# A change to a kernel

A Trainium2 kernel in raw Bass. Each change is traced through the code before it is run; then its result is given, and at the end why.

## The inputs

From the reference program:

~~~python
kernel_name = 'mk_seq_postln_d1_jaxref_r4_9dc92a'
_drawn_inputs = setup_inputs
def setup_inputs(seed: int=0):
    np.random.seed(seed)
    _w = jnp.asarray
    def _L0_attn_setup():
        import jax, jax.numpy as jnp
        import numpy as np
        D_MODEL = 256
        D_STATE = 64
        EXPAND = 2
        D_INNER = D_MODEL * EXPAND
        DT_RANK = 32
        B, L = (4, 1024)
        key = jax.random.key(seed)
        ks = jax.random.split(key, 8)
        s = lambda fan_in: 1.0 / np.sqrt(fan_in)
        return {'x': jax.random.normal(ks[0], (B, L, D_MODEL), dtype=jnp.float32), 'W_in': jax.random.uniform(ks[1], (2 * D_INNER, D_MODEL), minval=-s(D_MODEL), maxval=s(D_MODEL)), 'conv_w': jax.random.uniform(ks[2], (D_INNER, 1, 4), minval=-s(4), maxval=s(4)), 'conv_b': jax.random.uniform(ks[3], (D_INNER,), minval=-s(4), maxval=s(4)), 'W_x': jax.random.uniform(ks[4], (DT_RANK + 2 * D_STATE, D_INNER), minval=-s(D_INNER), maxval=s(D_INNER)), 'W_dt': jax.random.uniform(ks[5], (D_INNER, DT_RANK), minval=-s(DT_RANK), maxval=s(DT_RANK)), 'b_dt': jax.random.uniform(ks[6], (D_INNER,), minval=-s(DT_RANK), maxval=s(DT_RANK)), 'W_out': jax.random.uniform(ks[7], (D_MODEL, D_INNER), minval=-s(D_INNER), maxval=s(D_INNER))}
    _L0_attn_in = _L0_attn_setup()
    def _L0_ffn_setup():
        import jax, jax.numpy as jnp
        import numpy as np
        E = 16
        K = 4
        NG = 4
        TG = 2
        SCALE = 2.5
        NORM_TOPK = True
        H = 256
        I = 128
        SH_I = I * 2
        B, S = (2, 512)
        key = jax.random.key(seed)
        ks = jax.random.split(key, 9)
        def w(k, shape, fan_in):
            return jax.random.normal(k, shape, jnp.float32) * (1.0 / np.sqrt(fan_in))
        return {'hidden_states': jax.random.normal(ks[0], (B, S, H), jnp.float32), 'gate_w': w(ks[1], (E, H), H), 'gate_bias': jnp.zeros((E,), jnp.float32), 'Wg': w(ks[2], (E, I, H), H), 'Wu': w(ks[3], (E, I, H), H), 'Wd': w(ks[4], (E, H, I), I), 'Ws_g': w(ks[5], (SH_I, H), H), 'Ws_u': w(ks[6], (SH_I, H), H), 'Ws_d': w(ks[7], (H, SH_I), SH_I)}
    _L0_ffn_in = _L0_ffn_setup()
    _d = {'L0_attn_x': _L0_attn_in['x'], 'L0_attn_W_in': _L0_attn_in['W_in'], 'L0_attn_conv_w': _L0_attn_in['conv_w'], 'L0_attn_conv_b': _L0_attn_in['conv_b'], 'L0_attn_W_x': _L0_attn_in['W_x'], 'L0_attn_W_dt': _L0_attn_in['W_dt'], 'L0_attn_b_dt': _L0_attn_in['b_dt'], 'L0_attn_W_out': _L0_attn_in['W_out'], 'L0_ffn_gate_w': _L0_ffn_in['gate_w'], 'L0_ffn_gate_bias': _L0_ffn_in['gate_bias'], 'L0_ffn_Wg': _L0_ffn_in['Wg'], 'L0_ffn_Wu': _L0_ffn_in['Wu'], 'L0_ffn_Wd': _L0_ffn_in['Wd'], 'L0_ffn_Ws_g': _L0_ffn_in['Ws_g'], 'L0_ffn_Ws_u': _L0_ffn_in['Ws_u'], 'L0_ffn_Ws_d': _L0_ffn_in['Ws_d']}
    _x0 = _d['L0_attn_x']
    _d['L0_attn_x'] = jax.random.normal(jax.random.fold_in(jax.random.key(seed), 1), (2, 2048, 256), dtype=_x0.dtype)
    del _x0
    return _d
def setup_inputs(seed=0):
    import zlib
    import numpy as np
    out = dict(_drawn_inputs(seed))
    spreads = {'L0_ffn_gate_bias': (0.0, 0.1)}
    factors = {'L0_attn_W_x': 6.592, 'L0_attn_W_dt': 6.322, 'L0_attn_b_dt': 5.03}
    for name, (base, spread) in spreads.items():
        noise = np.random.default_rng([zlib.crc32(name.encode()), seed]).standard_normal(out[name].shape)
        drawn = base * np.exp(spread * noise) if base else spread * noise
        out[name] = jnp.asarray(drawn.astype(out[name].dtype))
    for name, factor in factors.items():
        out[name] = (out[name] * factor).astype(out[name].dtype)
    return out
~~~

## The kernel

This version passes the check below. Parts that the changes do not touch are left out, as marked.

~~~python
import concourse.bass as bass
from concourse import mybir
from contextlib import ExitStack
P = 128
F32 = mybir.dt.float32
F32R = mybir.dt.float32r
BF16 = mybir.dt.bfloat16
I32 = mybir.dt.int32
ALU = mybir.AluOpType
ACT = mybir.ActivationFunctionType
AX_X = mybir.AxisListType.X
EPS = 1e-5
SCALE = 2.5
TOP = 4
# ... lines 15 to 18 left out
EXP_MAX = 2.0 ** 60
def mamba_moe(nc, x_tok, x_T, w_in_T, conv_w, conv_b, w_x_T, w_dt_T, b_dt, w_out_T,
              gate_w_T, gate_bias, wg_T, wu_T, wd_T, ws_g_T, ws_u_T, ws_d_T, out, seq_len):
    N, D = x_tok.shape
    DI = w_in_T.shape[1] // 2
    R = w_dt_T.shape[0]
    TAPS = conv_w.shape[2]
    E, _, I = wg_T.shape
    SH = ws_d_T.shape[0]
    T = 512
    NT = N // T
    SUB = T // P
    KD, KI, KS = D // P, DI // P, SH // P
    NG = 4
    EG = E // NG
    ROW = D + 2 * E
# ... lines 35 to 40 left out
    HTILES = -(-(N // HALVES * TOP // P + E) // (SUB * RING)) * SUB * RING
    NTILES = HALVES * HTILES
    HALO = TAPS - 1
    x_buf = nc.dram_tensor("x_buf", (HALVES * HALF, ROW), F32).ap()
    y_buf = nc.dram_tensor("y_buf", (TOP * N, D), F32).ap()
    with ExitStack() as ctx:
# ... lines 47 to 50 left out
        psum = ctx.enter_context(nc.psum_tensor("psum", [P, 8, T], F32))
        res = sb("res", [P, N // P, D])
        ident = sb("ident", [P, P])
# ... lines 54 to 65 left out
        row, row_end = sb("row", [P, SUB, ROW]), sb("row_end", [P, SUB, ROW])
# ... lines 67 to 77 left out
        raw_d = sb("raw_d", [P, E, D], F32, p0)
        p1sb = lambda name, shape, dt=F32: sb(name, shape, dt, p0)
# ... lines 80 to 105 stand in the diff
        ones = p1sb("ones", [P, P], BF16)
        before = p1sb("before", [P, NG, NG])
        tok_row = p1sb("tok_row", [P, SUB])
        sg = p1sb("sg", [P, KS, T])
        sh = p1sb("sh", [P, KS, T])
# ... lines 111 to 125 left out
        pos8 = top8
# ... lines 127 to 132 stand in the diff
        t_hi, t_lo = ([p2sb(f"{n}{i}", [P, KD, T], F32R) for i in range(2)] for n in ("t_hi", "t_lo"))
        g_act = p2sb("g_act", [P, SUB, I])
# ... lines 135 to 137 left out
        assert 4 * KD * T + 2 * SUB * I + 2 * T + 2 * SUB * D == E * KD * 2 * I
        ew_d_lo = p2sb("ew_d_lo", [P, E, D], F32R)
# ... lines 140 to 159 stand in the diff
            tile_in0 tile_in1 tile_in2 tile_in3 t_mm t_h t_l gu_mm g_silu e_mul at_mm a_h a_l y_mm
# ... lines 161 to 171 left out
        def at_least(eng, name, n):
            if isinstance(n, int) and n <= 0:
                return
            eng.wait_ge(s[name], n)
# ... lines 176 to 179 left out
        NORM_STEPS = 4 + 3 * NEWTON
# ... lines 181 to 189 left out
        def is_first(j, u):
            return isinstance(j, int) and j == 0 and u == 0
        HQ, HB = HTILES // SUB, HTILES // SUB // RING
        NB = HALVES * HB
        HG = HT
# ... lines 195 to 214 left out
        def block_beside(j, u):
            first = isinstance(j, int) and j == NB - HG
# ... lines 217 to 234 left out
        def sum_of(g, i):
            return psum[:, 2 * (g - HG) + i // 2, (i % 2) * D:(i % 2 + 1) * D]
# ... lines 237 to 250 stand in the diff
        def _(sp_):
            sp_.dma_start(win_f, w_in_T.rearrange("(k p) n -> p k n", p=P)).then_inc(s["w_in_in"], 16)
            def load_x(t):
                at_least(sp_, "x_hi_done", t)
                at_least(sp_, "x_lo_done", t)
                sp_.dma_start(xT[:, :, :], x_T.rearrange("(k p) n -> p k n", p=P)[:, :, bass.ds(t * T, T)]) \
                   .then_inc(s["xT_in"], 16)
            def load_tok(t):
                at_least(sp_, "ln_in", 2 * t)
                sp_.dma_start(xtok, x_tok.rearrange("(n p) d -> p n d", p=P)[:, bass.ds(t * SUB, SUB), :]) \
                   .then_inc(s["xtok_in"], 16)
# ... lines 262 to 273 stand in the diff
            for i, w in enumerate((ws_g_T, ws_u_T)):
                sp_.dma_start(wsgu_f[:, :, i * SH:(i + 1) * SH],
                              w.rearrange("(k p) n -> p k n", p=P)).then_inc(s["w_sgu_in"], 16)
            sp_.dma_start(wsd[:, :, :], ws_d_T.rearrange("(k p) n -> p k n", p=P)).then_inc(s["w_sd_in"], 16)
# ... lines 278 to 303 left out
            at_least(sp_, "table_done", 2)
# ... lines 305 to 311 stand in the diff
                              [:, bass.ds(SUB * g + i, 1), :, :].squeeze(1)).then_inc(s[f"y_in{u}"], 16)
            def load_tiles(j, u):
                q, slot, turn, _ = quad(j, u)
# ... lines 315 to 320 stand in the diff
                       .then_inc(s[f"tile_in{slot}"], 16)
# ... lines 322 to 337 left out
        def _(pool):
# ... lines 339 to 357 left out
            nc.gpsimd.iota(tile_no[:, :], pattern=[[0, 1]], base=0, channel_multiplier=1,
# ... lines 359 to 382 stand in the diff
                at_least_alone(pool, "routed", t + 1)
                at_least_alone(pool, "row_x", t + 1)
                for b in range(SUB):
                    for k in range(TOP):
                        nc.gpsimd.indirect_dma_start(
                            out=x_buf, out_offset=bass.IndirectOffsetOnAxis(ap=row_id[:, b, k:k + 1], axis=0),
                            in_=row[:, b, :], in_offset=None).then_inc(s["sent"], 16)
            x_low(0)
# ... lines 391 to 397 stand in the diff
                if not first:
# ... lines 399 to 401 left out
                tile(t)
# ... lines 403 to 409 stand in the diff
                                        ALU.subtract).then_inc(s["ew_gu_low"], 1)
# ... lines 411 to 431 left out
        def split_mm(pe, o, w_hi, w_lo, v_hi, v_lo, start, stop):
            pe.matmul(o, w_hi, v_hi, start=start, stop=False)
            pe.matmul(o, w_hi, v_lo, start=False, stop=False)
# ... lines 435 to 456 stand in the diff
                at_least(pe, "x1T_h", t)
                at_least(pe, "x1T_l", t)
# ... lines 459 to 467 stand in the diff
                    o = psum[:, 4 + b // 2, (b % 2) * D:(b % 2 + 1) * D]
                    for c in range(KI):
                        mm = pe.matmul(o, m[:, c, b * P:(b + 1) * P], wout[:, c, :], start=c == 0, stop=c == KI - 1)
                    if b % 2:
                        mm.then_inc(s["wout_mm"], 1)
            def transposes(t):
                for b in range(SUB):
                    at_least(pe, "x1_done", SUB * t + b + 1)
                    for k in range(KD):
                        mm = pe.transpose(psum[:, 4 + k, b * P:(b + 1) * P], x1[:, b, k * P:(k + 1) * P], ident[:, :])
                mm.then_inc(s["xt_mm"], 1)
            def gate(t):
# ... lines 480 to 482 left out
                for b in range(SUB):
                    r = slice(b * P, (b + 1) * P)
                    for k in range(KD):
                        o = psum[:, 3, b * 2 * E:(b + 1) * 2 * E]
                        pe.matmul(o, x1T_hi[:, k, r], gw_split[:, k, :], start=k == 0, stop=False)
                        mm = pe.matmul(o, x1T_lo[:, k, r], gw_split[:, k, :], start=False, stop=k == KD - 1)
# ... lines 489 to 498 left out
            def ranks(t):
# ... lines 500 to 506 left out
                for b in range(SUB):
                    mm = pe.matmul(psum[:, 3, 3 * SUB * E:(3 * SUB + 1) * E], ones[:, :], sel16[:, b, :],
                                   start=b == 0, stop=b == SUB - 1)
                mm.then_inc(s["rank_mm"], 1)
            def shared_down(t):
                at_least(pe, "h_done", KS * (t + 1))
                for b in range(SUB):
                    o = psum[:, 6 + b // 2, (b % 2) * D:(b % 2 + 1) * D]
                    for c in range(KS):
                        mm = pe.matmul(o, sh[:, c, b * P:(b + 1) * P], wsd[:, c, :], start=c == 0, stop=c == KS - 1)
                    if b % 2:
                        mm.then_inc(s["sd_mm"], 1)
            def table_mm(h):
                at_least(pe, "table_step", TABLE_STEPS * (h + 1))
                for i, v in enumerate((tile_ef, tile_row)):
                    mm = pe.matmul(table_bank(h, i), v[:, :], ident[:, 0:HTILES], start=True, stop=True)
                mm.then_inc(s["table_mm"], 1)
# ... lines 524 to 540 stand in the diff
                    ranks(t - 1)
                if not last:
# ... lines 543 to 546 left out
                if not first:
                    shared_down(t - 1)
# ... lines 549 to 559 stand in the diff
            pe.wait_ge(s["gw_l"], 1)
            tile(0, first=True)
            pe.wait_ge(s["tri_ready"], 1)
            pe.wait_ge(s["ones_ready"], 1)
            pe.wait_ge(s["wsgu_h"], 1)
            pe.wait_ge(s["wsgu_l"], 1)
# ... lines 566 to 575 left out
            def turn_x(j, u):
                q, slot, turn, par = quad(j, u)
                at_least(pe, f"tile_in{slot}", 16 * SUB * (turn + 1))
                for k in range(KD):
                    at_least(pe, "t_l", KD * (q - 1) + k + 1)
                    for i in range(SUB):
                        mm = pe.transpose(psum[:, 2 + k, i * P:(i + 1) * P],
# ... lines 583 to 645 left out
            for g in range(HG, HALVES * HG):
                for i, (u, n) in enumerate(slots_of(g)):
                    at_least(pe, "y_paired", SUB * g + i + 1 - len(blocks_behind))
                    terms = (res[:, SUB * g + i, :], y_in[u][:, 0, :], y_in[u][:, 1, :])
                    for k, v in enumerate(terms):
                        mm = pe.matmul(sum_of(g, i), ident[:, :], v, start=k == 0, stop=k == len(terms) - 1)
                    mm.then_inc(s[f"y_used{u}"], 1)
        @block.scalar
        def _(act):
# ... lines 655 to 705 stand in the diff
                at_least(act, "sgu_mm", KS * t)
                A(x1T_hi[:, :, :], psum[:, 4:4 + KD, :], ACT.Copy).then_inc(s["x1T_h"], 1)
            def gate_exp(t):
                at_least(act, "gate_sum", t + 1)
# ... lines 710 to 759 stand in the diff
                    split_x(t + 2)
                if not last:
# ... lines 762 to 764 left out
                if last:
                    copy_row(t, row_end)
                gate_exp(t)
# ... lines 768 to 780 stand in the diff
            act.wait_ge(s["w_sgu_in"], 32)
            A(wsgu_hi[:, :, :], wsgu_f, ACT.Copy).then_inc(s["wsgu_h"], 1)
            act.wait_ge(s["win_l"], 1)
            act.wait_ge(s["wdt_l"], 1)
            act.wait_ge(s["wsgu_l"], 1)
# ... lines 786 to 791 left out
# ... lines 792 to 799 stand in the diff
                q, slot, turn, par = quad(j, u)
                at_least(act, "t_mm", KD * q + k + 1)
                at_least(act, "gu_mm", q - 1)
                A(t_hi[par][:, k, :], psum[:, 2 + k, :], ACT.Copy).then_inc(s["t_h"], 1)
# ... lines 804 to 849 left out
        def _(dve):
            V = nc.vector
            def f32(ap):
                return ap.bitcast(F32)
            def inverse_root(v, neg_half, half_bits, y, h, name, n):
# ... lines 855 to 859 left out
                V.tensor_scalar(neg_half, v, -0.5, None, ALU.mult).then_inc(s[name], 1)
# ... lines 861 to 863 left out
                for i in range(NEWTON):
                    then(V.tensor_tensor(h, y, y, ALU.mult))
                    then(V.tensor_tensor(h, h, neg_half, ALU.mult))
# ... lines 867 to 903 stand in the diff
                    V.tensor_tensor(m[:, c, :], m[:, c, :], sp[:, c, :], ALU.mult).then_inc(s["y_done"], 1)
# ... lines 905 to 911 stand in the diff
                                           psum[:, 4 + h, :].rearrange("p (b d) -> p b d", d=D),
                                           ALU.mult, ALU.add).then_inc(s["ln_in"], 1)
                for b in range(SUB):
                    at_least(dve, "ln_in", 2 * t + b // 2 + 1)
                    V.bn_stats(stats[:, b, :], x1[:, b, :]).then_inc(s["bn"], 1)
# ... lines 917 to 921 left out
                V.tensor_scalar(var[:, :], mv[:, :, 1], EPS, None, ALU.add).then_inc(s["norm_step"], 1)
                dve.wait_ge(s["norm_step"], n + 1)
                inverse_root(var[:, :], neg_half[:, :], half_bits[:, :], rstd[:, :], newton[:, :], "norm_step", n + 1)
                for b in range(SUB):
                    V.tensor_scalar(x1[:, b, :], x1[:, b, :], mv[:, b, 0:1], rstd[:, b:b + 1],
                                    ALU.subtract, ALU.mult).then_inc(s["x1_done"], 1)
            def x1T_low(t):
                at_least(dve, "x1T_h", t + 1)
                V.tensor_tensor(x1T_lo[:, :, :], psum[:, 4:4 + KD, :], f32(x1T_hi[:, :, :]), ALU.subtract) \
# ... lines 931 to 946 stand in the diff
                done[0] += 1
                ins.then_inc(s["route_step"], 1)
# ... lines 949 to 1060 left out
            def tile(t, first=False, last=False, more=True):
                if not last:
# ... lines 1063 to 1084 stand in the diff
                    if last:
# ... lines 1086 to 1091 left out
                if not first:
                    residual(t - 1)
# ... lines 1094 to 1100 stand in the diff
            V.memset(ones_f[:, :, :], 1.0).then_inc(s["pre_zero"], 1)
            V.memset(block_start[:, :, 1:E], 1.0).then_inc(s["pre_zero"], 1)
            V.memset(block_start[:, :, 0:1], 0.0).then_inc(s["pre_zero"], 1)
# ... lines 1104 to 1114 stand in the diff
            dve.wait_ge(s["wsgu_h"], 1)
            V.tensor_tensor(wsgu_lo[:, :, :], wsgu_f, f32(wsgu_hi[:, :, :]), ALU.subtract).then_inc(s["wsgu_l"], 1)
# ... lines 1117 to 1172 left out
            def norm(k):
                first, n = norm_blocks(k)
                steps = NORM_STEPS * k
# ... lines 1176 to 1188 left out
            def iteration(j, u):
# ... lines 1190 to 1192 left out
                if u + 2 < quads_left(j):
# ... lines 1194 to 1200 stand in the diff
                    if u == RING - 1:
# ... lines 1202 to 1266 left out
~~~

## The check

Each version is built for the chip and then run in the instruction-level simulator with its race detector on. The run must end, and the outputs must be finite and agree with the reference within bounds. A version can fail by a data race, a semaphore race, a deadlock, NaN or inf, wrong values, a read of memory that it has not written, or a refusal by the build. The simulator fills memory that was never written with NaN and refuses most reads of bytes that still belong to an earlier tile.

## Change 1, to the kernel above

~~~diff
--- before.py
+++ after.py
@@ -80,26 +80,25 @@
         win_hi, win_lo = (p1sb(n, [P, KD, 2 * DI], F32R) for n in ("win_hi", "win_lo"))
         xT = p1sb("xT", [P, KD, T])
         x_hi, x_lo = (p1sb(n, [P, KD, T], F32R) for n in ("x_hi", "x_lo"))
-        xs = p1sb("xs", [P, KI, HALO + T])
         xc = p1sb("xc", [P, KI, T])
         zs = p1sb("zs", [P, KI, T])
         m = p1sb("m", [P, KI, T])
         sp = p1sb("sp", [P, KI, T])
-        wx = p1sb("wx", [P, KI, 2 * R])
-        wdt_hi = p1sb("wdt_hi", [2 * R, DI], F32R)
-        wdt_lo = p1sb("wdt_lo", [R, DI], F32R)
+        KDT = 3 * R + 2
+        wx = p1sb("wx", [P, KI, 3 * R])
+        wdt = p1sb("wdt", [KDT, DI], F32R)
         wout = p1sb("wout", [P, KI, D])
-        dt = p1sb("dt", [2 * R, T], F32R)
+        dt = p1sb("dt", [KDT, T], F32R)
+        halo_x = p1sb("halo_x", [P, KI, HALO])
+        halo_3, halo_2, halo_1 = (p1sb(f"halo_{n}", [P, KI, n]) for n in (3, 2, 1))
         x1 = p1sb("x1", [P, SUB, D])
         x1T_hi, x1T_lo = (p1sb(n, [P, KD, T], F32R) for n in ("x1T_hi", "x1T_lo"))
         gw = p1sb("gw", [P, KD, E])
         gw_split = p1sb("gw_split", [P, KD, 2 * E], F32R)
         gw_hi, gw_lo = (gw_split[:, :, i * E:(i + 1) * E] for i in range(2))
-        wsgu_hi, wsgu_lo = (p1sb(n, [P, KD, 2 * SH], F32R) for n in ("wsgu_hi", "wsgu_lo"))
-        wsd = p1sb("wsd", [P, KS, D])
         cw_taps = p1sb("cw_taps", [P, KI, TAPS])
         cbias = p1sb("cbias", [P, KI])
-        dtbias = p1sb("dtbias", [P, KI])
+        wsd = p1sb("wsd", [P, KS, D])
         gbias = p1sb("gbias", [P, E])
         keep = p1sb("keep", [P, NT])
         tri = p1sb("tri", [P, P], BF16)
@@ -127,6 +126,7 @@
         nabove, wsum = p1sb("nabove", [P, SUB]), p1sb("wsum", [P, SUB])
         ones_f = p1sb("ones_f", S3)
         block_start = p1sb("block_start", S3)
+        wsgu_hi, wsgu_lo = (p1sb(n, [P, KD, 2 * SH], F32R) for n in ("wsgu_hi", "wsgu_lo"))
         p0.close()
         p2 = ctx.enter_context(ExitStack())
         p2sb = lambda name, shape, dt=F32: sb(name, shape, dt, p2)
@@ -140,20 +140,21 @@
         ew_gu_hi, ew_gu_lo = (p2sb(n, [P, E, KD, 2 * I], F32R) for n in ("ew_gu_hi", "ew_gu_lo"))
         y_id = [p2sb(f"y_id{i}", [P, SUB], I32) for i in range(RING)]
         tiles_in = p2sb("tiles_in", [P, RING, SUB, ROW])
+        y_in = [p2sb(f"y_in{i}", [P, TOP, D]) for i in range(SUB)]
         ew_d_hi = p2sb("ew_d_hi", [P, E, D], F32R)
-        y_in = [p2sb(f"y_in{i}", [P, TOP, D]) for i in range(SUB)]
         p2.close()
         p3 = ctx.enter_context(ExitStack())
         y_in += [sb(f"y_in{i}", [P, TOP, D], F32, p3) for i in range(SUB, 2 * SUB)]
         win_f = sp[:, :, :].rearrange("p a b -> p (a b)").rearrange("p (k n) -> p k n", k=KD)
         wsgu_f = sh[:, :, :]
-        wdt_f = sg[0:2 * R, 0, :]
+        wdt_f = sg[0:KDT, 0, :]
         names = """w_in_in w_x_in w_dt_in w_out_in gate_in w_sgu_in w_sd_in consts_in
-            win_h win_l wdt_h wdt_l gw_h gw_l wsgu_h wsgu_l
+            win_h win_l wdt_h wdt_l wdt_step gw_h gw_l wsgu_h wsgu_l
             ones_ready keep_one keep_ready pre_zero id_zero id_ready tri_one tri_ready before_one before_ready const_ready
-            xT_in xtok_in x_hi_done x_lo_done s1_mm s1_evac halo_done conv_step tap_done conv_step_pool xc_done m_done
-            wx_mm dt_hi dt_lo wdt_mm exp_done exp_clamped ln_done sp_done y_done
-            wout_mm ln_in bn bn_mv norm_step x1_done x1_twice xt_mm x1T_h x1T_l
+            xT_in xtok_in x_hi_done x_lo_done x_mm z_mm x_evac z_evac halo_in halo_step halo_done conv_step halo_added
+            xc_done m_done
+            wx_mm dt_hi dt_lo dt_ones wdt_mm abs_done exp_done ln_done sp_done y_done
+            wout_mm ln_in bn bn_mv norm_step x1_done xt_mm x1T_h x1T_l
             gate_mm gate_sum gate_exp route_step sel_done rank_mm routed row_x sent
             sgu_mm ssilu h_done sd_mm res_done
             raw_in table_step table_mm table_done pad_at_done pad_ready pads_out ew_hi ew_gu_low ew_d_low
@@ -237,14 +238,10 @@
         PART = E // 4
         gu_parts = [slice(i * PART, (i + 1) * PART) for i in range(4)]
         d_parts = [slice(0, E // 2), slice(E // 2, E)]
-        CONV_DVE = KI // 2
-        STEPS_DVE, STEPS_POOL = HALO * CONV_DVE, HALO * (KI - CONV_DVE)
-        tap_out = [sg[:, 0, :], sg[:, 1, :], sh[:, 0, :], sh[:, 1, :], zs[:, 2, :], zs[:, 3, :]]
-        assert len(tap_out) == STEPS_POOL
-        def tap_added(eng, t, n):
-            if isinstance(t, int) and not 0 < t < NT:
-                return
-            at_least(eng, "conv_step_pool", STEPS_POOL * t + n)
+        HALO_STEPS = 5
+        def x_bank(c):
+            return c % 2
+        Z_BANK = 2
         block = ctx.enter_context(nc.Block())
         taps = cw_taps
         @block.sync
@@ -262,12 +259,15 @@
             load_x(0)
             sp_.dma_start(cw_taps[:, :, :], conv_w).then_inc(s["consts_in"], 16)
             sp_.dma_start(cbias[:, :], conv_b).then_inc(s["consts_in"], 16)
-            sp_.dma_start(dtbias[:, :], b_dt).then_inc(s["consts_in"], 16)
             sp_.dma_start(gbias[:, :], gate_bias.to_broadcast([P, E])).then_inc(s["consts_in"], 16)
-            for i in range(2):
+            for i in range(3):
                 sp_.dma_start(wx[:, :, i * R:(i + 1) * R],
                               w_x_T.rearrange("(k p) n -> p k n", p=P)[:, :, 0:R]).then_inc(s["w_x_in"], 16)
                 sp_.dma_start(wdt_f[i * R:(i + 1) * R, :], w_dt_T).then_inc(s["w_dt_in"], 16)
+            with nc.allow_non_contiguous_dma(reason="one row of 512 biases, once"):
+                for i in range(2):
+                    sp_.dma_start(wdt_f[3 * R + i:3 * R + i + 1, :].rearrange("o (c p) -> o c p", p=P),
+                                  b_dt.rearrange("p c -> c p").unsqueeze(0)).then_inc(s["w_dt_in"], 16)
             sp_.dma_start(wout[:, :, :], w_out_T.rearrange("(k p) n -> p k n", p=P)).then_inc(s["w_out_in"], 16)
             load_tok(0)
             sp_.dma_start(gw[:, :, :], gate_w_T.rearrange("(k p) n -> p k n", p=P)).then_inc(s["gate_in"], 16)
@@ -305,7 +305,6 @@
             at_least(sp_, "wout_mm", 2 * NT)
             at_least(sp_, "xt_mm", NT)
             at_least(sp_, "row_x", NT)
-            at_least(sp_, "x1_twice", NT)
             def load_results(g, i, u, n):
                 at_least(sp_, f"y_used{u}", n - 1)
                 sp_.dma_start(y_in[u][:, :, :], y_buf.rearrange("(k n p) d -> p n k d", k=TOP, p=P)
@@ -315,6 +314,10 @@
                 if isinstance(j, int) and j == HB and u == 0:
                     rows_sent(1)
                     at_least(sp_, "table_done", 4)
+                if is_first(j, u - 2):
+                    at_least(sp_, "x1T_l", NT)
+                    at_least(sp_, "gate_mm", NT)
+                    at_least(sp_, "sgu_mm", KS * NT)
                 at_least(sp_, "y_id_done", SUB * (q - RING + 1))
                 for i, first in enumerate(table_values(sp_, tile_at, q, HALVES * HALF - P)):
                     sp_.dma_start(tiles_in[:, slot, i, :], x_buf[bass.ds(first, P), :]) \
@@ -359,24 +362,17 @@
                            allow_small_or_imprecise_dtypes=True).then_inc(s["const_ready"], 1)
             nc.gpsimd.memset(pad_row[:, 0:D + E], 0.0)
             nc.gpsimd.memset(pad_row[:, D + E:ROW], float(TOP * N)).then_inc(s["pad_ready"], 1)
-            def conv(t):
-                for n in range(STEPS_POOL):
-                    c = CONV_DVE + n // HALO
-                    at_least(pool, "tap_done", STEPS_POOL * (t - 1) + n + 1)
-                    if n % HALO:
-                        tap_added(pool, t, n)
-                    nc.gpsimd.tensor_tensor(xc[:, c, :], xc[:, c, :], tap_out[n], ALU.add) \
-                             .then_inc(s["conv_step_pool"], 1)
             def gate_product(t):
                 for c in range(KI):
                     at_least(pool, "xc_done", KI * t + c + 1)
-                    at_least(pool, "s1_evac", 2 * KI * t + KI + c + 1)
+                    at_least(pool, "z_evac", KI * t + c + 1)
                     if c == 0:
                         at_least(pool, "wout_mm", 2 * t)
                     nc.gpsimd.tensor_tensor(m[:, c, :], xc[:, c, :], zs[:, c, :], ALU.mult).then_inc(s["m_done"], 1)
             def x_low(t):
                 at_least(pool, "x_hi_done", t + 1)
-                at_least(pool, "s1_mm", 2 * KI * t)
+                at_least(pool, "x_mm", KI * t)
+                at_least(pool, "z_mm", KI * t)
                 nc.gpsimd.tensor_tensor(x_lo[:, :, :], xT[:, :, :], x_hi[:, :, :].bitcast(F32), ALU.subtract) \
                          .then_inc(s["x_lo_done"], 1)
             def send(t, row=row, row_id=row_id):
@@ -391,7 +387,6 @@
             x_low(1)
             gate_product(0)
             def tile(t, first=False, more=True):
-                conv(t + 1)
                 gate_product(t + 1)
                 if more:
                     x_low(t + 2)
@@ -403,7 +398,7 @@
             tile(NT - 2, more=False)
             for i in range(len(gu_parts)):
                 r = gu_parts[i]
-                if i >= len(gu_parts) // 2:
+                if i >= 1:
                     at_least(pool, "wout_mm", 2 * NT)
                 at_least(pool, "ew_hi", i + 1)
                 nc.gpsimd.tensor_tensor(ew_gu_lo[:, r, :, :], raw_gu[:, r, :, :], ew_gu_hi[:, r, :, :].bitcast(F32),
@@ -435,22 +430,30 @@
             return pe.matmul(o, w_lo, v_hi, start=False, stop=stop)
         @block.tensor
         def _(pe):
-            def in_proj(t, chunks):
-                for j in chunks:
-                    if j == 0:
-                        at_least(pe, "x_hi_done", t + 1)
-                        at_least(pe, "x_lo_done", t + 1)
-                    at_least(pe, "s1_evac", 2 * KI * t + j - 1)
-                    for k in range(KD):
-                        mm = split_mm(pe, psum[:, j % 2, :], win_hi[:, k, j * P:(j + 1) * P],
-                                      win_lo[:, k, j * P:(j + 1) * P], x_hi[:, k, :], x_lo[:, k, :],
-                                      k == 0, k == KD - 1)
-                    mm.then_inc(s["s1_mm"], 1)
+            def project(o, t, j):
+                for k in range(KD):
+                    mm = split_mm(pe, o, win_hi[:, k, j * P:(j + 1) * P], win_lo[:, k, j * P:(j + 1) * P],
+                                  x_hi[:, k, :], x_lo[:, k, :], k == 0, k == KD - 1)
+                return mm
+            def x_proj(t, c):
+                if c == 0:
+                    at_least(pe, "x_hi_done", t + 1)
+                    at_least(pe, "x_lo_done", t + 1)
+                at_least(pe, "conv_step", HALO * (KI * t + c - 1))
+                at_least(pe, "halo_in", KI * t + c - 1)
+                project(psum[:, x_bank(c), :], t, c).then_inc(s["x_mm"], 1)
+            def z_proj(t, c):
+                if c == 0:
+                    at_least(pe, "dt_lo", t)
+                else:
+                    at_least(pe, "z_evac", KI * t + c)
+                project(psum[:, Z_BANK, :], t, KI + c).then_inc(s["z_mm"], 1)
             def dt_in(t):
-                at_least(pe, "dt_lo", t)
+                at_least(pe, "z_evac", KI * (t + 1))
                 for c in range(KI):
                     at_least(pe, "xc_done", KI * t + c + 1)
-                    mm = pe.matmul(psum[0:2 * R, 2, :], wx[:, c, :], xc[:, c, :], start=c == 0, stop=c == KI - 1)
+                    mm = pe.matmul(psum[0:3 * R, Z_BANK, :], wx[:, c, :], xc[:, c, :],
+                                   start=c == 0, stop=c == KI - 1)
                 mm.then_inc(s["wx_mm"], 1)
             def dt_out(t, chunks):
                 at_least(pe, "dt_lo", t + 1)
@@ -459,9 +462,8 @@
                 for c in chunks:
                     if c >= 2:
                         at_least(pe, "sp_done", KI * t + c - 1)
-                    pe.matmul(psum[:, 4 + c % 2, :], wdt_hi[:, c * P:(c + 1) * P], dt[:, :], start=True, stop=False)
-                    pe.matmul(psum[:, 4 + c % 2, :], wdt_lo[:, c * P:(c + 1) * P], dt[0:R, :],
-                              start=False, stop=True).then_inc(s["wdt_mm"], 1)
+                    pe.matmul(psum[:, 4 + c % 2, :], wdt[:, c * P:(c + 1) * P], dt[:, :],
+                              start=True, stop=True).then_inc(s["wdt_mm"], 1)
             def out_proj(t):
                 at_least(pe, "y_done", KI * (t + 1))
                 for b in range(SUB):
@@ -524,17 +526,24 @@
             def tile(t, first=False, last=False):
                 dt_out(t, range(0, 2))
                 if not last:
-                    in_proj(t + 1, range(0, KI))
+                    x_proj(t + 1, 0)
+                    x_proj(t + 1, 1)
                 dt_out(t, range(2, KI))
+                if not last:
+                    z_proj(t + 1, 0)
                 if not first:
                     shared_up(t - 1, 0)
                 if not last:
-                    in_proj(t + 1, range(KI, KI + 2))
+                    z_proj(t + 1, 1)
+                    x_proj(t + 1, 2)
                 out_proj(t)
                 if not last:
-                    in_proj(t + 1, range(KI + 2, 2 * KI))
+                    x_proj(t + 1, 3)
+                    z_proj(t + 1, 2)
                 if not first:
                     shared_up(t - 1, 1)
+                if not last:
+                    z_proj(t + 1, 3)
                 if last:
                     table_mm(0)
                 if not first and not last:
@@ -549,11 +558,18 @@
                 gate(t)
             pe.wait_ge(s["win_h"], 1)
             pe.wait_ge(s["win_l"], 1)
-            in_proj(0, range(2 * KI))
-            pe.wait_ge(s["w_x_in"], 32)
+            for c in range(2):
+                x_proj(0, c)
+            for c in range(2):
+                z_proj(0, c)
+            for c in range(2, KI):
+                x_proj(0, c)
+                z_proj(0, c)
+            pe.wait_ge(s["w_x_in"], 48)
             dt_in(0)
             pe.wait_ge(s["wdt_h"], 1)
             pe.wait_ge(s["wdt_l"], 1)
+            pe.wait_ge(s["dt_ones"], 1)
             pe.wait_ge(s["w_out_in"], 16)
             pe.wait_ge(s["id_ready"], 1)
             pe.wait_ge(s["gw_h"], 1)
@@ -655,51 +671,41 @@
             A = nc.scalar.activation
             def split_x(t):
                 at_least(act, "xT_in", 16 * (t + 1))
-                at_least(act, "s1_mm", 2 * KI * t)
+                at_least(act, "x_mm", KI * t)
+                at_least(act, "z_mm", KI * t)
                 A(x_hi[:, :, :], xT[:, :, :], ACT.Copy).then_inc(s["x_hi_done"], 1)
             def conv_in(t, chunks):
                 for c in chunks:
-                    at_least(act, "s1_mm", 2 * KI * t + c + 1)
+                    at_least(act, "x_mm", KI * t + c + 1)
                     at_least(act, "halo_done", t + 1)
                     at_least(act, "m_done", KI * t)
                     at_least(act, "wx_mm", t)
-                    A(xs[:, c, HALO:HALO + T], psum[:, c % 2, :], ACT.Copy)
-                    A(xc[:, c, :], psum[:, c % 2, :], ACT.Identity, bias=cbias[:, c:c + 1],
-                      scale=taps[:, c, HALO:HALO + 1]).then_inc(s["s1_evac"], 1)
-            def taps_out(t, steps):
-                for n in steps:
-                    c, k = CONV_DVE + n // HALO, n % HALO
-                    at_least(act, "s1_evac", 2 * KI * t + c + 1)
-                    at_least(act, "m_done", KI * t)
-                    at_least(act, "h_done", KS * (t - 2))
-                    at_least(act, "sd_mm", 2 * (t - 2))
-                    A(tap_out[n], xs[:, c, k:k + T], ACT.Copy, scale=taps[:, c, k:k + 1]).then_inc(s["tap_done"], 1)
+                    A(xc[:, c, :], psum[:, x_bank(c), :], ACT.Identity, bias=cbias[:, c:c + 1],
+                      scale=taps[:, c, HALO:HALO + 1]).then_inc(s["x_evac"], 1)
+                    A(halo_x[:, c, :], psum[:, x_bank(c), T - HALO:T], ACT.Copy).then_inc(s["halo_in"], 1)
             def silu_z(t, chunks):
                 for c in chunks:
-                    if c >= 2:
-                        tap_added(act, t, len(tap_out) - KI + c + 1)
-                    at_least(act, "s1_mm", 2 * KI * t + KI + c + 1)
+                    at_least(act, "z_mm", KI * t + c + 1)
                     at_least(act, "m_done", KI * t)
-                    A(zs[:, c, :], psum[:, c % 2, :], ACT.Silu).then_inc(s["s1_evac"], 1)
-            def silu_xc(t):
-                for c in range(KI):
-                    if c < CONV_DVE:
-                        at_least(act, "conv_step", STEPS_DVE * t + HALO * (c + 1))
-                    else:
-                        at_least(act, "conv_step_pool", STEPS_POOL * t + HALO * (c - CONV_DVE + 1))
+                    A(zs[:, c, :], psum[:, Z_BANK, :], ACT.Silu).then_inc(s["z_evac"], 1)
+            def silu_xc(t, chunks):
+                for c in chunks:
+                    at_least(act, "halo_added", 2 * t + c // 2 + 1)
                     A(xc[:, c, :], xc[:, c, :], ACT.Silu).then_inc(s["xc_done"], 1)
             def dt_high(t):
                 at_least(act, "wx_mm", t + 1)
                 at_least(act, "wdt_mm", KI * t)
-                A(dt[:, :], psum[0:2 * R, 2, :], ACT.Copy).then_inc(s["dt_hi"], 1)
-            def exps(t, chunks):
+                A(dt[0:3 * R, :], psum[0:3 * R, Z_BANK, :], ACT.Copy).then_inc(s["dt_hi"], 1)
+            def log_part(t, chunks):
                 for c in chunks:
                     at_least(act, "wdt_mm", KI * t + c + 1)
                     at_least(act, "y_done", KI * t)
-                    A(sp[:, c, :], psum[:, 4 + c % 2, :], ACT.Exp, bias=dtbias[:, c:c + 1]).then_inc(s["exp_done"], 1)
-            def logs(t, chunks):
+                    A(sp[:, c, :], psum[:, 4 + c % 2, :], ACT.Abs).then_inc(s["abs_done"], 1)
                 for c in chunks:
-                    at_least(act, "exp_clamped", KI * t + c + 1)
+                    at_least(act, "abs_done", KI * t + c + 1)
+                    A(sp[:, c, :], sp[:, c, :], ACT.Exp, scale=-1.0).then_inc(s["exp_done"], 1)
+                for c in chunks:
+                    at_least(act, "exp_done", KI * t + c + 1)
                     A(sp[:, c, :], sp[:, c, :], ACT.Ln, bias=1.0).then_inc(s["ln_done"], 1)
             def x1T_high(t):
                 at_least(act, "xt_mm", t + 1)
@@ -710,50 +716,50 @@
                 A(score[:, :, :], score[:, :, :], ACT.Exp, scale=-1.0).then_inc(s["gate_exp"], 1)
             def shared_silu(t, i):
                 at_least(act, "sgu_mm", KS * t + i + 1)
-                tap_added(act, t + 2, i + 1)
                 A(sg[:, i, :], psum[:, 6, :], ACT.Silu).then_inc(s["ssilu"], 1)
             def copy_row(t, row=row):
                 at_least(act, "x1_done", SUB * (t + 1))
                 if row is not row_end:
                     at_least(act, "sent", 16 * SUB * TOP * t)
+                    at_least(act, "res_done", 2 * t)
                 A(row[:, :, 0:D], x1[:, :, :], ACT.Copy).then_inc(s["row_x"], 1)
-                A(res[:, bass.ds(t * SUB, SUB), :], x1[:, :, :], ACT.Copy, scale=2.0).then_inc(s["x1_twice"], 1)
             def weights_high(i):
                 at_least(act, "raw_in", 16 * 3 * E)
-                at_least(act, "s1_mm", 2 * KI * NT)
+                at_least(act, "x_mm", KI * NT)
+                at_least(act, "z_mm", KI * NT)
                 at_least(act, "m_done", KI * NT)
                 at_least(act, "wx_mm", NT)
                 A(ew_gu_hi[:, gu_parts[i], :, :], raw_gu[:, gu_parts[i], :, :], ACT.Copy).then_inc(s["ew_hi"], 1)
             def tile(t, first=False, last=False, more=True):
-                exps(t, range(0, 2))
-                if not last:
-                    conv_in(t + 1, range(0, 1))
-                logs(t, range(0, 2))
-                if not last:
-                    conv_in(t + 1, range(1, KI))
-                exps(t, range(2, KI))
-                if not last:
-                    taps_out(t + 1, range(0, 1))
-                logs(t, range(2, KI))
-                if not last:
-                    taps_out(t + 1, range(1, STEPS_POOL))
+                log_part(t, range(0, 2))
+                if not last:
+                    conv_in(t + 1, range(0, 2))
+                log_part(t, range(2, KI))
                 if last:
                     weights_high(0)
+                if not last:
+                    silu_z(t + 1, range(0, 1))
                 if not first:
                     shared_silu(t - 1, 0)
+                if not last:
+                    silu_z(t + 1, range(1, 2))
                 if last:
                     weights_high(1)
                 if not last:
-                    silu_z(t + 1, range(0, 2))
+                    conv_in(t + 1, range(2, 3))
+                    silu_xc(t + 1, range(0, 2))
                 if not first:
                     copy_row(t - 1)
                 if last:
                     weights_high(2)
                 if not last:
-                    silu_xc(t + 1)
-                    silu_z(t + 1, range(2, KI))
+                    conv_in(t + 1, range(3, KI))
+                    silu_z(t + 1, range(2, 3))
                 if not first:
                     shared_silu(t - 1, 1)
+                if not last:
+                    silu_z(t + 1, range(3, KI))
+                    silu_xc(t + 1, range(2, KI))
                 if last:
                     weights_high(3)
                 if more:
@@ -768,13 +774,16 @@
             act.wait_ge(s["w_in_in"], 16)
             A(win_hi[:, :, :], win_f, ACT.Copy).then_inc(s["win_h"], 1)
             split_x(0)
-            act.wait_ge(s["consts_in"], 64)
-            conv_in(0, range(KI))
-            silu_z(0, range(KI))
+            act.wait_ge(s["consts_in"], 48)
+            conv_in(0, range(0, 2))
+            silu_z(0, range(0, 2))
+            for c in range(2, KI):
+                conv_in(0, range(c, c + 1))
+                silu_z(0, range(c, c + 1))
             split_x(1)
-            silu_xc(0)
-            act.wait_ge(s["w_dt_in"], 32)
-            A(wdt_hi[:, :], wdt_f, ACT.Copy).then_inc(s["wdt_h"], 1)
+            silu_xc(0, range(KI))
+            act.wait_ge(s["w_dt_in"], 80)
+            A(wdt[:, :], wdt_f, ACT.Copy).then_inc(s["wdt_h"], 1)
             dt_high(0)
             act.wait_ge(s["gate_in"], 16)
             A(gw_hi, gw[:, :, :], ACT.Copy).then_inc(s["gw_h"], 1)
@@ -792,8 +801,7 @@
             tile(NT - 1, last=True, more=False)
             shared_silu(NT - 1, 0)
             shared_silu(NT - 1, 1)
-            at_least(act, "row_x", NT)
-            at_least(act, "x1_twice", NT)
+            at_least(act, "sgu_mm", KS * NT)
             for r in d_parts:
                 A(ew_d_hi[:, r, :], raw_d[:, r, :], ACT.Copy).then_inc(s["ew_hi"], 1)
             def x_high(j, u, k):
@@ -867,37 +875,47 @@
                     then(V.scalar_tensor_tensor(y, h, 1.5, y, ALU.add, ALU.mult))
                 return n
             def halo(t):
-                at_least(dve, "conv_step", STEPS_DVE * t)
-                at_least(dve, "conv_step_pool", STEPS_POOL * t)
-                at_least(dve, "s1_evac", 2 * KI * (t - 1) + KI)
-                V.tensor_scalar(xs[:, :, 0:HALO], xs[:, :, T:T + HALO], keep[:, bass.ds(t, 1)], None, ALU.mult) \
-                 .then_inc(s["halo_done"], 1)
-            def conv(t, chunks):
-                for c in chunks:
-                    for k in range(HALO):
-                        n = STEPS_DVE * t + HALO * c + k
-                        if k == 0:
-                            at_least(dve, "s1_evac", 2 * KI * t + c + 1)
-                            at_least(dve, "halo_done", t + 1)
-                        elif c < CONV_DVE:
-                            at_least(dve, "conv_step", n)
-                        else:
-                            at_least(dve, "conv_step_pool", n - STEPS_DVE)
-                        V.scalar_tensor_tensor(xc[:, c, :], xs[:, c, k:k + T], taps[:, c, k:k + 1], xc[:, c, :],
-                                               ALU.mult, ALU.add).then_inc(s["conv_step"] if c < CONV_DVE else s["conv_step_pool"], 1)
+                n = HALO_STEPS * t
+                at_least(dve, "halo_in", KI * t)
+                at_least(dve, "halo_added", 2 * t)
+                for h, k in ((halo_3, 0), (halo_2, 1), (halo_1, 2)):
+                    ins = V.scalar_tensor_tensor(h[:, :, :], halo_x[:, :, k:HALO], keep[:, bass.ds(t, 1)],
+                                                 taps[:, :, k:k + 1].to_broadcast([P, KI, HALO - k]),
+                                                 ALU.mult, ALU.mult)
+                    ins.then_inc(s["halo_step"], 1)
+                at_least(dve, "halo_step", n + 2)
+                V.tensor_tensor(halo_3[:, :, 0:2], halo_3[:, :, 0:2], halo_2[:, :, :], ALU.add) \
+                 .then_inc(s["halo_step"], 1)
+                at_least(dve, "halo_step", n + 4)
+                V.tensor_tensor(halo_3[:, :, 0:1], halo_3[:, :, 0:1], halo_1[:, :, :], ALU.add) \
+                 .then_inc(s["halo_step"], 1)
+                at_least(dve, "halo_step", n + HALO_STEPS)
+                V.tensor_copy(halo_2[:, 0, 0:1], halo_1[:, 0, :]).then_inc(s["halo_done"], 1)
+            def conv(t, c):
+                n = HALO * (KI * t + c)
+                at_least(dve, "x_evac", KI * t + c + 1)
+                at_least(dve, "halo_in", KI * t + c + 1)
+                for d in range(1, HALO + 1):
+                    if d > 1:
+                        at_least(dve, "conv_step", n + d - 1)
+                    V.scalar_tensor_tensor(xc[:, c, d:T], psum[:, x_bank(c), 0:T - d],
+                                           taps[:, c, HALO - d:HALO - d + 1], xc[:, c, d:T],
+                                           ALU.mult, ALU.add).then_inc(s["conv_step"], 1)
+            def conv_halo(t, i):
+                at_least(dve, "conv_step", HALO * (KI * t + 2 * i + 2))
+                at_least(dve, "halo_step", HALO_STEPS * (t + 1))
+                c = slice(2 * i, 2 * i + 2)
+                V.tensor_tensor(xc[:, c, 0:HALO], xc[:, c, 0:HALO], halo_3[:, c, :], ALU.add) \
+                 .then_inc(s["halo_added"], 1)
             def dt_low(t):
                 at_least(dve, "dt_hi", t + 1)
                 V.tensor_tensor(dt[R:2 * R, :], psum[R:2 * R, 2, :], f32(dt[R:2 * R, :]), ALU.subtract) \
                  .then_inc(s["dt_lo"], 1)
-            def clamp(t, chunks):
-                for c in chunks:
-                    at_least(dve, "exp_done", KI * t + c + 1)
-                    V.tensor_scalar(sp[:, c, :], sp[:, c, :], EXP_MAX, None, ALU.min).then_inc(s["exp_clamped"], 1)
             def softplus(t, chunks):
                 for c in chunks:
                     at_least(dve, "ln_done", KI * t + c + 1)
-                    V.scalar_tensor_tensor(sp[:, c, :], psum[:, 4 + c % 2, :], dtbias[:, c:c + 1], sp[:, c, :],
-                                           ALU.add, ALU.max).then_inc(s["sp_done"], 1)
+                    V.scalar_tensor_tensor(sp[:, c, :], psum[:, 4 + c % 2, :], 0.0, sp[:, c, :],
+                                           ALU.max, ALU.add).then_inc(s["sp_done"], 1)
                 for c in chunks:
                     at_least(dve, "sp_done", KI * t + c + 1)
                     at_least(dve, "m_done", KI * t + c + 1)
@@ -905,7 +923,6 @@
             def layer_norm(t):
                 at_least(dve, "xtok_in", 16 * (t + 1))
                 at_least(dve, "row_x", t)
-                at_least(dve, "x1_twice", t)
                 for h in range(2):
                     at_least(dve, "wout_mm", 2 * t + h + 1)
                     V.scalar_tensor_tensor(x1[:, 2 * h:2 * h + 2, :], xtok[:, 2 * h:2 * h + 2, :], 2.0,
@@ -931,16 +948,15 @@
                  .then_inc(s["x1T_l"], 1)
             def shared_act(t, i):
                 at_least(dve, "ssilu", KS * t + i + 1)
-                tap_added(dve, t + 2, KS + i + 1)
                 at_least(dve, "sd_mm", 2 * t)
                 V.tensor_tensor(sh[:, i, :], sg[:, i, :], psum[:, 7, :], ALU.mult).then_inc(s["h_done"], 1)
-            def residual(t):
+            def residual(t, row=row):
+                at_least(dve, "row_x", t + 1)
                 for h in range(2):
                     at_least(dve, "sd_mm", 2 * t + h + 1)
-                    at_least(dve, "x1_twice", t + 1)
-                    r = res[:, bass.ds(t * SUB + 2 * h, 2), :]
-                    V.tensor_tensor(r, r, psum[:, 6 + h, :].rearrange("p (b d) -> p b d", d=D), ALU.add) \
-                     .then_inc(s["res_done"], 1)
+                    V.scalar_tensor_tensor(res[:, bass.ds(t * SUB + 2 * h, 2), :], row[:, 2 * h:2 * h + 2, 0:D], 2.0,
+                                           psum[:, 6 + h, :].rearrange("p (b d) -> p b d", d=D),
+                                           ALU.mult, ALU.add).then_inc(s["res_done"], 1)
             done = [0]
             STEPS = 45
             def step(ins, t, wait=True, alone=False):
@@ -1063,22 +1079,24 @@
                     halo(t + 1)
                 if not first:
                     route(t - 1)
-                clamp(t, range(0, 2))
+                softplus(t, range(0, 2))
+                if not last:
+                    conv(t + 1, 0)
+                softplus(t, range(2, KI))
+                if not last:
+                    conv(t + 1, 1)
+                    conv_halo(t + 1, 0)
                 if not first:
                     pick(t - 1)
-                softplus(t, range(0, 2))
-                if not last:
-                    conv(t + 1, range(0, 1))
-                clamp(t, range(2, KI))
-                softplus(t, range(2, KI))
-                if not last:
-                    conv(t + 1, range(1, 2))
-                if not first:
                     shared_act(t - 1, 0)
                     if last:
                         table(0)
                     if not last:
                         choose(t - 1)
+                if not last:
+                    conv(t + 1, 2)
+                    conv(t + 1, 3)
+                    conv_halo(t + 1, 1)
                 layer_norm(t)
                 if not first:
                     shared_act(t - 1, 1)
@@ -1094,7 +1112,8 @@
             dve.wait_ge(s["win_h"], 1)
             V.tensor_tensor(win_lo[:, :, :], win_f, f32(win_hi[:, :, :]), ALU.subtract).then_inc(s["win_l"], 1)
             V.memset(keep[:, :], 1.0).then_inc(s["keep_one"], 1)
-            V.memset(xs[:, :, T:T + HALO], 0.0).then_inc(s["keep_one"], 1)
+            V.memset(halo_x[:, :, :], 0.0).then_inc(s["keep_one"], 1)
+            V.memset(dt[3 * R:KDT, :].bitcast(F32), 1.0).then_inc(s["dt_ones"], 1)
             dve.wait_ge(s["keep_one"], 2)
             for t in range(0, NT, seq_len // T):
                 V.memset(keep[:, t:t + 1], 0.0).then_inc(s["keep_ready"], 1)
@@ -1104,11 +1123,23 @@
             for v in ends:
                 V.memset(v[:, 0:8], 0.0).then_inc(s["pre_zero"], 1)
             dve.wait_ge(s["keep_ready"], N // seq_len)
-            dve.wait_ge(s["consts_in"], 64)
+            dve.wait_ge(s["consts_in"], 48)
             halo(0)
-            conv(0, range(KI))
+            for c in range(KI):
+                conv(0, c)
+                if c % 2:
+                    conv_halo(0, c // 2)
             dve.wait_ge(s["wdt_h"], 1)
-            V.tensor_tensor(wdt_lo[:, :], wdt_f[0:R, :], f32(wdt_hi[0:R, :]), ALU.subtract).then_inc(s["wdt_l"], 1)
+            dve.wait_ge(s["id_ready"], 1)
+            low, bias = slice(2 * R, 3 * R), slice(3 * R, KDT)
+            V.tensor_tensor(wdt_f[bias, :], wdt_f[bias, :], f32(wdt[bias, :]), ALU.subtract).then_inc(s["wdt_step"], 1)
+            V.tensor_scalar(wdt[bias, :], f32(wdt[bias, :]), ident[bias, 3 * R:3 * R + 1], None, ALU.mult) \
+             .then_inc(s["wdt_step"], 1)
+            dve.wait_ge(s["wdt_step"], 2)
+            V.scalar_tensor_tensor(wdt[bias, :], wdt_f[bias, :], ident[bias, 3 * R + 1:3 * R + 2], f32(wdt[bias, :]),
+                                   ALU.mult, ALU.add).then_inc(s["wdt_step"], 1)
+            dve.wait_ge(s["wdt_step"], 3)
+            V.tensor_tensor(wdt[low, :], wdt_f[low, :], f32(wdt[low, :]), ALU.subtract).then_inc(s["wdt_l"], 1)
             dt_low(0)
             dve.wait_ge(s["gw_h"], 1)
             V.tensor_tensor(gw_lo, gw[:, :, :], f32(gw_hi), ALU.subtract).then_inc(s["gw_l"], 1)
@@ -1194,7 +1225,7 @@
                     for k in range(KD):
                         x_low(j, u + 2, k)
                 if is_first(j, u):
-                    residual(NT - 1)
+                    residual(NT - 1, row_end)
                 act_low(j, u)
                 result_rows(j, u, experts)
                 if isinstance(j, int) and j == 0:
~~~

### Trace

1. Hunks in order.
 - Buffers: `xs`, `wdt_hi`, `wdt_lo` and `dtbias` go. `wdt` and `dt` become 98 rows (3·32+2), `wx` 96 columns. `halo_x` and `halo_3/2/1` arrive, `wsd` moves, `wsgu_hi/lo` move to the end, and `y_in` and `ew_d_hi` swap.
 - Semaphores: `s1_mm`/`s1_evac` split into `x_mm`, `z_mm`, `x_evac`, `z_evac`. `halo_in`, `halo_step`, `halo_added`, `dt_ones`, `abs_done` and `wdt_step` are new. `x1_twice`, the pool conv and the clamp go.
 - Sync: three copies of `wx` and `wdt`, two bias rows, new waits before tile slot 2.
 - Pool: no conv; the `ew_gu_lo` wait starts at `i >= 1`.
 - PE: x chunks in banks 0 and 1, z in bank 2; one K=98 matmul for dt.
 - ACT: `log_part`, `halo_x`, a new order in `tile`.
 - DVE: halo arithmetic, conv reading PSUM, new softplus, `residual` reading `row`, a bias split.

2. Overlay in bytes, counted from the end of `raw_d`. T=512, KI=4, KD=2, NT=8. Phase 1: `win_hi/lo` 0–16384, `xT` to 20480, `x_hi/lo` to 28672, `xc` to 36864, `zs` to 45056, `m` to 53248, `sp` to 61440, `wx` to 62976, `wdt` to 65024, `wout` to 69120, `dt` to 71168, halos about 144–192 bytes. `x1` ends near 75.4K, `x1T_hi/lo` near 83.6K, then the gate weights and taps to about 84.05K. Phase 2: `ew_gu_hi` 0–32768, `ew_gu_lo` to 65536, `y_id`, then `tiles_in` (4 slots of 4608) to about 84.1K, `y_in` to 100.5K, `ew_d_hi` to 116.9K.

3. Is `ew_gu_lo` early over live data? Part 0 (32768–40960) covers `xc` chunks 2–3 and `zs` chunks 0–1. Pool waits `ew_hi` 1, and ACT got there past `m_done` 32 and `wx_mm` 8, so their readers have finished. Part 1 reaches `m`, read by `out_proj`; `if i >= 1:` waits `wout_mm` 16. Parts 2 and 3 (`m`, `sp`, `wx`, `wdt`, start of `wout`) stand behind the same wait. The move from 2 to 1 is what the new offsets need.

4. `tiles_in`: slot 0 covers `wout` and `dt`, slot 1 `dt`, the halos and most of `x1`, ending near 74.9K, below `x1T_hi`. `wout_mm`, `xt_mm` and `row_x` cover these, and nothing else reads the normalised `x1` now that the doubled copy is gone. Slot 2 enters `x1T_hi`, slot 3 `x1T_lo` and `gw_split`. `is_first(j, u - 2)` is true at j=0, u=2, and waits `x1T_l` 8, `gate_mm` 8 and `sgu_mm` 16.

5. `ew_d_hi` now starts at about 100.5K. `sh` ends near 95.1K; the routing scratch of lines 111–125 is left out, then comes `wsgu`. ACT waits `sgu_mm` 16, which covers `wsgu`. Whether more than about 5.4 KB of scratch lies between cannot be seen. `y_in` takes the scratch region and is loaded only beside late blocks, after the phase-1 engines' work.

6. PSUM banks 0 and 1. `x_proj(t, c)` waits `conv_step` 3(4t+c−1) and `halo_in` 4t+c−1. Tile 0, c=2: 3 and 1, so conv chunk 0 and both ACT reads of bank 0 are over. t=1, c=0: 9 and 3, through chunk 2, the last user of bank 0. t=7, c=3: 90 and 30, through chunk 1 of that tile. ACT and DVE in one bank would collide, as the Trainium skill's PSUM page says even for two reads; `conv` waits `x_evac` and `halo_in` of its chunk, so ACT is out. Reading one PSUM input plus SBUF `xc` is legal on VectorE.

7. Bank 2: `z_proj(t,0)` waits `dt_lo` t, which follows `dt_hi`; later c wait `z_evac` 4t+c; `dt_in` waits `z_evac` 4(t+1). One user at a time.

8. Halo values: position 0 needs x[−3]·tap0 + x[−2]·tap1 + x[−1]·tap2. `halo_3[0]` plus `halo_2[0]` plus `halo_1[0]` gives that; position 1 gets `halo_3[1]+halo_2[1]`. Waits n+2, n+4, n+5 order the same-engine read-after-writes. `halo_x` starts as zero under `keep_one` 2. ACT overwrites it only after `halo_done` t+1; the next `halo` waits `halo_in` 4t and `halo_added` 2t. In `conv`, d=1 takes tap 2 and d=3 tap 0, with a wait between taps. `conv_halo` waits `conv_step` 12t+6(i+1), and `silu_xc` waits for it.

9. dt product: `wdt` rows 0–63 high, 64–95 low; `dt` rows high, low, high, ones. That gives hh + hl + lh. Bias: rows 96–97 both hold b; `wdt_f` becomes b−hi; the identity columns 96 and 97 leave hi in row 96 and lo in row 97. `wdt_step` 2 and 3 order the instructions behind the first two. Start partition 96 and the pointer scalars are in one quadrant. Counts: 80 = 3·16+2·16, `w_x_in` 48, consts 48. `dt_ones` is awaited by PE. The ones go through an F32 view of an F32R tile; the value 1.0 needs no rounding, and whether the builder objects to the view is not shown.

10. Softplus is max(x,0)+ln(1+exp(−|x|)): no overflow, so the dropped clamp is not needed. `abs_done`, `exp_done` and `ln_done` order the in-place chain; `sp_done` holds PE off banks 4 and 5.

11. `residual(t)` reads `row` after `row_x` t+1. `copy_row(t)` waits `res_done` 2t, that is `residual(t-1)`. In tile 7, `copy_row(6)` waits 12, met in tile 6. `row_end` takes tile 7, and `residual(NT - 1, row_end)` names it.

12. Deadlock, middle tile t. DVE runs `halo`, `route`, `softplus` 0–1, `conv` 0. `conv` 0 needs ACT `conv_in` 0, after `log_part` 0–1, and PE `x_proj` 0, both free. `softplus` 2–3 needs PE `dt_out` 2–3, after x1, which needs only old conv steps. PE x2 needs `conv` 0; `out_proj` needs `softplus`; x3 needs `conv` 1; z3 needs `silu_z` 2, after ACT `conv_in` 3. None needs DVE `conv` 2, so even if `choose` waits for `ranks` behind z3, PE can reach it. ACT `silu_xc` 0–1 needs `conv_halo` 0, which precedes `pick`. Tile 0: PE order x0 x1 z0 z1 x2 z2 x3 z3 matches ACT's order. DVE's new `id_ready` wait needs the unseen identity setup, which does not appear to hang on `wdt_l`. No cycle found.

13. Weighing: the riskiest new access is the tile load over `x1T`, closed by the three waits under `is_first(j, u - 2)`. What remains open is the unseen scratch size under `ew_d_hi` (a race if large) and the F32 view of `dt` (a refusal). Neither is shown to fail, so the forecast is a pass.

Verdict before the run: it passes the check (chance of passing: 75 in 100).

### Result

The version passed the check. It also gave the right result on a Trainium2 chip.

## Why change 1 passed

A near version read memory that it had not written, or went out of bounds:

~~~text
RuntimeError: Attempt to read data for sbuf tensor x1T_hi (id: 46) accessed memory that's potentially conflicting with
  - tiles_in (line 48, 
~~~

From that version to this one:

~~~diff
--- before.py
+++ after.py
@@ -97,8 +97,7 @@
         gw_split = p1sb("gw_split", [P, KD, 2 * E], F32R)
         gw_hi, gw_lo = (gw_split[:, :, i * E:(i + 1) * E] for i in range(2))
-        wsgu_hi, wsgu_lo = (p1sb(n, [P, KD, 2 * SH], F32R) for n in ("wsgu_hi", "wsgu_lo"))
-        wsd = p1sb("wsd", [P, KS, D])
         cw_taps = p1sb("cw_taps", [P, KI, TAPS])
         cbias = p1sb("cbias", [P, KI])
+        wsd = p1sb("wsd", [P, KS, D])
         gbias = p1sb("gbias", [P, E])
         keep = p1sb("keep", [P, NT])
@@ -128,4 +127,5 @@
         ones_f = p1sb("ones_f", S3)
         block_start = p1sb("block_start", S3)
+        wsgu_hi, wsgu_lo = (p1sb(n, [P, KD, 2 * SH], F32R) for n in ("wsgu_hi", "wsgu_lo"))
         p0.close()
         p2 = ctx.enter_context(ExitStack())
@@ -141,6 +141,6 @@
         y_id = [p2sb(f"y_id{i}", [P, SUB], I32) for i in range(RING)]
         tiles_in = p2sb("tiles_in", [P, RING, SUB, ROW])
+        y_in = [p2sb(f"y_in{i}", [P, TOP, D]) for i in range(SUB)]
         ew_d_hi = p2sb("ew_d_hi", [P, E, D], F32R)
-        y_in = [p2sb(f"y_in{i}", [P, TOP, D]) for i in range(SUB)]
         p2.close()
         p3 = ctx.enter_context(ExitStack())
@@ -315,4 +315,8 @@
                     rows_sent(1)
                     at_least(sp_, "table_done", 4)
+                if is_first(j, u - 2):
+                    at_least(sp_, "x1T_l", NT)
+                    at_least(sp_, "gate_mm", NT)
+                    at_least(sp_, "sgu_mm", KS * NT)
                 at_least(sp_, "y_id_done", SUB * (q - RING + 1))
                 for i, first in enumerate(table_values(sp_, tile_at, q, HALVES * HALF - P)):
@@ -798,5 +802,5 @@
             shared_silu(NT - 1, 0)
             shared_silu(NT - 1, 1)
-            at_least(act, "row_x", NT)
+            at_least(act, "sgu_mm", KS * NT)
             for r in d_parts:
                 A(ew_d_hi[:, r, :], raw_d[:, r, :], ACT.Copy).then_inc(s["ew_hi"], 1)
~~~

The easiest place to break is the `tiles_in` overlay. Counted from the end of `raw_d`, without padding, `tiles_in` starts at 65,600 bytes (`ew_gu_hi` and `ew_gu_lo` 65,536, `y_id` 64) and each of its four slots takes 4,608. Slot 2 is then 74,816 to 79,424 and slot 3 runs on to 84,032. `x1T_hi` lies at about 75,408 to 79,504, followed by `x1T_lo` and the gate weights.

The older waits do not cover this. `xt_mm` counts transposes, which come before `x1T_hi` is even written, and `row_x` concerns `x1`. The block under `if is_first(j, u - 2):` waits for `x1T_l` 8, `gate_mm` 8 and `sgu_mm` 16. So the last VectorE read and the last gate and shared matmuls are over before slot 2 is loaded.

The near version lacks that block, and its message names exactly a read of `x1T_hi` against `tiles_in`. The message does not say which reader: likely a late gate or shared matmul, or `x1T_low`. The other differing hunks do not move these two tensors.

The rule comes from the code's overlay and the message: a load over an older tile must be ordered after that tile's last reader. Chip behaviour of the near version is not shown.

The trace in hindsight. The forecast was right. Step 4 decided it: it placed slots 2 and 3 over `x1T_hi` and `x1T_lo` and named the three waits with 8, 8 and 16; the near version's message confirms `tiles_in` over `x1T_hi`; it names neither the slot nor `x1T_lo`. Step 5 rested on left-out lines for the scratch size under `ew_d_hi`, and on unprinted lines for "loaded only beside late blocks". Its `sgu_mm` wait is already implied by `shared_silu(NT - 1, 1)`, which waits for the same 16. Step 4's slot numbering rests on the left-out `quad`. The pass settles the open doubts of steps 5, 9 and 12 for the check: no conflict under `ew_d_hi`, the F32 view of `dt` accepted, no hang at `id_ready`. The chip gave the right result too.

To carry over. When a resize or reorder slides a later phase's buffer over earlier ones, recompute the byte ranges per slot and check that the load into each slot is ordered after the last reader of every tensor beneath it, not merely after that tensor's producer.
